# A change to a kernel

A Trainium2 kernel in raw Bass. Each change is traced through the code before it is run; then its result is given, and at the end why.

## The inputs

From the reference program:

~~~python
kernel_name = 'mk_adj_resnorm_d2_adj_r2_97ec63'
~~~

The reference program's inputs, by name, type and shape:

~~~text
x: float32 [4096, 512]
adj: float32 [4096, 4096]
L0_gnn_key: float32 [4096, 512]
L0_gnn_value: float32 [4096, 512]
L0_gnn_Wq: float32 [512, 512]
L0_gnn_bq: float32 [512]
L0_gnn_Wk: float32 [512, 512]
L0_gnn_bk: float32 [512]
L0_gnn_Wv: float32 [512, 512]
L0_gnn_bv: float32 [512]
L0_gnn_Wm: float32 [512, 512]
L0_gnn_bm: float32 [512]
L1_gnn_W: float32 [512, 512]
L1_gnn_b: float32 [512]
~~~

## The kernel

This version passes the check below. Parts that the changes do not touch are left out, as marked.

~~~python
import concourse.bass as bass
from concourse import mybir
from contextlib import ExitStack
fp32 = mybir.dt.float32
f32r = mybir.dt.float32r
fp16 = mybir.dt.float16
bf16 = mybir.dt.bfloat16
u32 = mybir.dt.uint32
ALU = mybir.AluOpType
ACT = mybir.ActivationFunctionType
AX = mybir.AxisListType
HI, LO = 0, 1
PASSES = ((HI, HI), (LO, HI), (HI, LO))
# ... lines 14 to 32 left out
def attention_then_aggregation(nc, x, x_t, adj, key_t0, key_t1, value, wq, bq, wk, bk, wv, bv, wm_t, bm, w1, b1, out):
    N, D = x.shape
    P = 128
    KD = D // P
    NT = N // P
# ... lines 38 to 66 left out
    with ctx:
        ps = ctx.enter_context(nc.psum_tensor("ps", [P, 8, C], fp32))
# ... lines 69 to 130 left out
        with ExitStack() as second:
            Y = sb(second, "Y", [P, NT, 2, D], fp16)
# ... lines 133 to 149 left out
        AT = ((AT00, AT01), (AT10, AT11))
# ... lines 151 to 157 left out
        with ExitStack() as raw:
            wa = sb(raw, "wa", [P, KD, D], fp32)
            wb = sb(raw, "wb", [P, KD, D], fp32)
            wd = sb(raw, "wd", [P, KD, D], fp32)
            wc = sb(raw, "wc", [P, KD, D], fp32)
# ... lines 163 to 167 left out
        V = sb(body, "V", [P, 2, MT, D], fp16)
# ... lines 169 to 185 left out
        vraw = (wb, wc, wd, wa)
        prob = sb(body, "prob", [P, 2, HALF], fp32)
        Phl = sb(body, "Phl", [P, 2, 2, HALF], fp16)
        PT = sb(body, "PT", [P, 2, 2, MT, P], fp16)
# ... lines 190 to 192 left out
        with ExitStack() as turned_rows:
            x1T = sb(turned_rows, "x1T", [P, 2, KD, P], fp16)
# ... lines 195 to 200 left out
        x1hl = sb(body, "x1hl", [P, 2, D], fp16)
        Uhl = sb(body, "Uhl", [P, 2, D], fp16)
        UT = sb(body, "UT", [P, 2, 2, KD, P], fp16)
# ... lines 204 to 211 left out
        s_w = [sem("wq_wk_in%d" % e) for e in range(KD)]
        ch_in, vv_ld = s_w[0], s_w[1]
        s_wv, s_wm, s_bc, s_bm = sem("wv_in"), sem("wm_then_w1_in"), sem("bias_columns_in"), sem("bm_then_b1_in")
# ... lines 215 to 242 left out
        s_max, s_nb = sem("row_maximum"), sem("row_maximum_scaled")
        s_exp, s_keep = sem("exponentials_made"), sem("row_sum_kept")
        p_hi, p_lo = sem("prob_hi"), sem("prob_lo")
        ph_in = [sem("probT_hi_in%d" % b) for b in range(2)]
        pl_in = [sem("probT_lo_in%d" % b) for b in range(2)]
        p_use, o_mm = sem("probT_used"), sem("output_made")
        u_ev, u_mg = sem("first_half_copied"), sem("halves_merged")
        o_st = [sem("output_stored%d" % b) for b in range(2)]
        kv_ld, b_hi, b_lo = sem("second_half_in"), sem("second_half_hi"), sem("second_half_lo")
        v1_st = sem("second_values_stored")
        vp_in = [sem("vp_in%d" % c) for c in range(MC)]
        m_step, m_w = sem("merge_step"), sem("merge_maximum_and_weights")
        u_hi, u_lo = sem("merged_hi"), sem("merged_lo")
        uh_in = [sem("mergedT_hi_in%d" % b) for b in range(2)]
        ul_in = [sem("mergedT_lo_in%d" % b) for b in range(2)]
        z_mm, s_z, xb = sem("z_made"), sem("z_out"), sem("bias_added")
        r_step = sem("row_deviation_step")
        w_mx, w_hi, w_lo, w_turned = sem("w1_maximum"), sem("w1_hi"), sem("w1_lo"), sem("w1_turned")
        x1_full, x1_hi, x1_lo = sem("x1_normalised"), sem("x1_hi"), sem("x1_lo")
        x1t_in, y_mm = sem("x1T_in"), sem("y_made")
        y_hi, y_lo, y_st = sem("y_hi"), sem("y_lo"), sem("y_stored")
        y_ld = [(key_in[c], 32) for c in range(MC)] + [(v_in[c], 32) for c in range(2)] + [(sem("y_loaded6"), 16)]
        y_cp, yf_st, ts_st = sem("y_copied"), sem("y_copy_stored"), sem("signed_sums_stored")
        yp_in = [sem("y_copy_in%d" % b) for b in range(2)]
        ts_ld = [sem("signed_sums_loaded%d" % c) for c in range(3)]
        at_in = [[sem("adj_pair%d_tile%d_in" % (h, k)) for k in range(2)] for h in range(2)]
        f_mm, f_out = sem("aggregate_made"), sem("aggregate_out")
        t_rec, t_sub = sem("y_joined"), sem("signed_sums_made")
        t_hi2, t_lo2 = sem("signed_sums_hi"), sem("signed_sums_lo")
        s_prod, s_cp, s_comb, c_step = sem("product_made"), sem("product_copied"), sem("adj_sum_made"), sem("block_sum_step")
        zf_in = [sem("x1_tile_in%d" % k) for k in range(2)]
        f_step, f_res = sem("output_deviation_step"), sem("result_made")
        out_st = [sem("result_stored%d" % k) for k in range(2)]
        BT = 4
        BS, BU, BZ, BY = 0, 4, 6, 7
        def scale_bank(k):
            return k % 4
        SCALE_AT = {(0, 1): S_X[1], (0, 3): S_W, (2, 2): S_V, (5, 2): S_K}
        for G in range(2, NG):
            SCALE_AT[G - 1, 0] = S_X[G]
        def turned(k):
            return k + 1 if k < S_T else k
        def steps(k):
            return 3 * k + sum(1 for q in S_X if q < k) - (1 if k > S_T else 0)
        MAXIMA_MADE = {S_A: 1, S_W: 2, S_V: 3, S_K: 4, S_T: 6, S_K2: 7, S_V2: 8, S_1: 9}
        MAXIMA, SPLIT = 4, NT // 2
        VALUE_HIGH = {2: (0,), 3: (1,), 4: (2,), 5: (3,)}
        VALUE_LOW = {3: (0,), 4: (1,), 5: (2,), 6: (3,)}
        def place(p, k):
            return 2 * p + (k if p < PLAIN else 1 - k)
        def before(b, j):
            return (0, j) if b == 1 else (1, j - 1)
        with nc.Block() as block:
            @block.sync
            def _(sp):
                for e in range(KD):
                    sp.dma_start(wa[:, e, :], wq[e * P:(e + 1) * P, :]).then_inc(s_w[e], 16)
                    sp.dma_start(wb[:, e, :], wk[e * P:(e + 1) * P, :]).then_inc(s_w[e], 16)
                with nc.allow_non_contiguous_dma(reason="three bias vectors, once"):
                    for n, b in enumerate((bq, bk, bv)):
                        sp.dma_start(bcol[:, n, :], b.rearrange("(k p) -> p k", p=P)).then_inc(s_bc, 16)
                def rows_in(G):
                    wait(sp, xt_lo, G - 2)
                    sp.dma_start(xraw[:, G % 3, :, :], x_t[G, :, :, :]).then_inc(xr_in[G % 3], 16)
                sp.dma_start(wd[:, :, :], wm_t.rearrange("(e p) o -> p e o", p=P)).then_inc(s_wm, 16)
                sp.dma_start(wc[:, :, :], wv.rearrange("(e p) d -> p e d", p=P)).then_inc(s_wv, 16)
                rows_in(0)
                sp.dma_start(bias_o[:, :], bm.rearrange("(a n) -> a n", a=1).to_broadcast([P, D])).then_inc(s_bm, 16)
                for G in range(1, NG):
                    rows_in(G)
                def load_t(g, n):
                    wait(sp, t_lo, g)
                    sp.dma_start(t_in[:, :], t_dram[n, :, :]).then_inc(t_ld, 16)
                def load_x(n, b):
                    sp.dma_start(x_in[:, b, :], x[bass.ds(n * P, P), :]).then_inc(x_ld[b], 16)
                def load_x_again(n, b):
                    wait(sp, s_z, n - 1)
                    load_x(n, b)
                def store_adj(g, n, b, j, half):
                    wait(sp, o_mm, g - 1)
                    sp.wait_ge(adj_in[b], 16 * (j + 1))
                    sp.dma_start(adj_bf[bass.ds(n * P, P), half * HALF:(half + 1) * HALF], adjh[:, b, :])\
                      .then_inc(ab_st[b], 16)
                def scales_made():
                    sp.wait_ge(s_sig, 4)
                def turn_prob(g, b):
                    if not isinstance(g, int):
                        sp.to_reg(g + 1)
                    scales_made()
                    sp.wait_ge(p_hi, g + 1)
                    sp.dma_start_transpose(PT[:, b, HI, :, :], Phl[:, b, HI, :]).then_inc(ph_in[b], 16)
                    scales_made()
                    sp.wait_ge(p_lo, g + 1)
                    sp.dma_start_transpose(PT[:, b, LO, :, :], Phl[:, b, LO, :]).then_inc(pl_in[b], 16)
                def store_first(g, n, b):
                    sp.wait_ge(u_ev, g + 1)
                    sp.dma_start(o_dram[bass.ds(n * P, P), :], z_out[:, b, :]).then_inc(o_st[b], 16)
                def load_chunk(u, b, c):
                    sp.wait_ge(kv_mx, 2 * MC + u)
                    if b == 0:
                        src = key_t1[bass.ds(c * TC, TC), :, :, :].rearrange("m p k n -> p m (k n)")
                    else:
                        src = value[bass.ds(HALF + c * C, C), :].rearrange("(k p) d -> p k d", p=P)
                    sp.dma_start(kv_chunk[:, :, :], src).then_inc(ch_in, 16)
                def load_key(i):
                    wait(sp, b_lo, 2 * i - 1)
                    sp.dma_start(kv_in[:, :], key_t1[bass.ds(i, 1), :, :, :].rearrange("a p k n -> p (a k n)")).then_inc(kv_ld, 16)
                def load_value(i):
                    wait(sp, b_lo, 2 * i)
                    sp.dma_start(vv_in[:, :], value[bass.ds(HALF + i * P, P), :]).then_inc(vv_ld, 16)
                def store_value(i):
                    sp.wait_ge(b_lo, 2 * i + 2)
                    sp.dma_start(vp_dram[:, :, i, :], vvhl[:, :, :]).then_inc(v1_st, 16)
                def first_step(g, b, j, chunk=None, tile=None):
                    nb, nj = 1 - b, j + b
                    load_t(g + 2, (g + 2) % NT if isinstance(g, int) else g + 2)
                    wait(sp, s_c, g)
                    load_x(g + 1, nb)
                    store_adj(g, g, b, j, 0)
                    if chunk is not None:
                        load_chunk(2 * chunk + b, b, chunk)
                    turn_prob(g, b)
                    if isinstance(g, int) and g == 2:
# ... lines 366 to 413 left out
                def load_o(g, n, b):
                    wait(sp, u_lo, g - NT - 1)
# ... lines 416 to 419 left out
                def turn_x1(n):
                    if not isinstance(n, int):
                        sp.to_reg(n)
                    scales_made()
                    sp.wait_ge(x1_hi, n + 1)
                    wait(sp, y_mm, n)
                    sp.dma_start_transpose(x1T[:, HI, :, :], x1hl[:, HI, :]).then_inc(x1t_in, 16)
                    scales_made()
                    sp.wait_ge(x1_lo, n + 1)
                    sp.dma_start_transpose(x1T[:, LO, :, :], x1hl[:, LO, :]).then_inc(x1t_in, 16)
# ... lines 430 to 432 left out
                def turn_merged(g, b):
                    scales_made()
                    sp.wait_ge(u_hi, g - NT + 1)
                    wait(sp, z_mm, g - NT - 1)
                    sp.dma_start_transpose(UT[:, b, HI, :, :], Uhl[:, HI, :]).then_inc(uh_in[b], 16)
                    scales_made()
                    sp.wait_ge(u_lo, g - NT + 1)
                    sp.dma_start_transpose(UT[:, b, LO, :, :], Uhl[:, LO, :]).then_inc(ul_in[b], 16)
# ... lines 441 to 457 left out
                def second_step(n, b, j, merged, rows, products, copied=False, sums=False, copies=False):
# ... lines 459 to 465 left out
                    if copies:
                        if isinstance(n, int) and n == NT - NP + TC:
                            sp.wait_ge(yf_st, 16 * NP)
                        load_copy(n - NP - TC, b)
                    if isinstance(n, int) and n == NT - 1:
                        for k in range(2):
                            sp.wait_ge(ab_st[k], 16 * (NT // 2 + NP // 2 + 1))
                        sp.wait_ge(p_lo, g)
                        for part in range(PARTS):
                            adj_part(0, 0, part)
                        sp.wait_ge(ph_in[0], 16 * NT)
                        sp.wait_ge(pl_in[0], 16 * NT)
                        for part in range(2):
                            adj_part(0, 1, part)
                    turn_prob(g, b)
                    if rows:
                        turn_x1(n - 3)
                        store_x1(n - 3, 1 - b)
                    if products:
                        store_y(n - 4)
                    if copied:
                        store_copy(n - 4, b)
                    if isinstance(n, int) and n == NT - 1:
                        load_x_again(n, b)
                    if merged:
                        turn_merged(g - 1, 1 - b)
                    if sums:
                        store_sums(n - NP - TC - 1)
                load_t(NT + 2, 2)
                store_adj(NT, 0, 0, NT // 2, 1)
                sp.wait_ge(v1_st, 16 * MT)
                for c in range(MC - 1):
                    load_second_values(c)
                turn_prob(NT, 0)
                load_second_values(MC - 1)
                store_first(NT - 1, NT - 1, 1)
                for b in range(2):
                    sp.wait_ge(o_st[b], 16 * (NT // 2))
                load_o(NT, 0, 0)
                second_step(1, 1, NT // 2, True, False, False)
                second_step(2, 0, NT // 2 + 1, True, False, False)
                for s in (HI, LO):
                    scales_made()
                    sp.wait_ge(w_lo, 1)
                    sp.dma_start_transpose(W1T[:, s, :, :, :].rearrange("p o k n -> p (o k) n"),
                                           w1hl[:, s, :, :].rearrange("p o e -> p (o e)")).then_inc(w_turned, 16)
                second_step(3, 1, NT // 2 + 1, True, True, False)
                FIRST = NP + TC
                with sp.Fori(2, FIRST // 2) as i:
                    for b in range(2):
                        second_step(2 * i + b, b, NT // 2 + i, True, True, True, copied=True)
                second_step(FIRST, 0, NT // 2 + FIRST // 2, True, True, True, copies=True)
                second_step(FIRST + 1, 1, NT // 2 + FIRST // 2, True, True, True, copies=True, sums=True)
                with sp.Fori(FIRST // 2 + 1, NT // 2 - 1) as i:
                    for b in range(2):
                        second_step(2 * i + b, b, NT // 2 + i, True, True, True, copies=True, sums=True)
                second_step(NT - 2, 0, NT - 1, True, True, True, copies=True, sums=True)
                second_step(NT - 1, 1, NT - 1, True, True, True, sums=True)
                last = 2 * NT - 1
                turn_x1(NT - 3)
                store_x1(NT - 3, 1)
                for part in range(2, PARTS):
                    adj_part(0, 1, part)
                turn_merged(last, 1)
                sp.wait_ge(p_lo, 2 * NT)
                for part in range(PARTS):
                    adj_part(1, 0, part)
                turn_x1(NT - 2)
                store_x1(NT - 2, 0)
                sp.wait_ge(y_st, 16 * (NT - TC))
                sp.dma_start(b1_rep[:, :], b1.rearrange("(a n) -> a n", a=1).to_broadcast([P, D])).then_inc(s_bm, 16)
                turn_x1(NT - 1)
                store_x1(NT - 1, 1)
                sp.wait_ge(ph_in[1], 16 * NT)
                sp.wait_ge(pl_in[1], 16 * NT)
                for part in range(PARTS):
                    adj_part(1, 1, part)
                def load_row(p, k):
                    t = p + NP * k
                    if p > 0:
                        sp.wait_ge(f_step, (ROOT_STEPS + 3) * place(p - 1, k) + 1)
                    sp.dma_start(zf[:, k, :], x1_dram[t * P:(t + 1) * P, :]).then_inc(zf_in[k], 16)
                for b in range(2):
                    sp.wait_ge(ab_st[b], 16 * NT)
                    sp.wait_ge(o_st[b], 16 * NT)
                for k in range(2):
                    load_row(0, k)
                for p in range(NP):
                    if p + 2 < NP:
                        q = p - PLAIN
                        if q < 0:
                            sp.wait_ge(f_mm, 2 * (p + 1))
                        else:
                            sp.wait_ge(s_prod, 7 * q + 6)
                            sp.wait_ge(s_comb, 4 * (q + 1))
                        for k in range(2):
                            adj_tile(p + 2, k)
                    if p + 1 < NP:
                        for k in range(2):
                            load_row(p + 1, k)
                for k in (1, 0):
                    t = NP - 1 + NP * k
                    sp.wait_ge(f_res, place(NP - 1, k) + 1)
                    sp.dma_start(out[t * P:(t + 1) * P, :], y[:, k, :]).then_inc(last_st, 16)
                sp.wait_ge(last_st, 32)
                for k in range(2):
                    sp.wait_ge(out_st[k], 16 * (NP - 1))
            @block.gpsimd
            def _(pool):
                nc.gpsimd.memset(ident[:, :], 0.0).then_inc(s_const, 1)
                nc.gpsimd.memset(ones[:, :], 1.0).then_inc(s_const, 1)
                pool.wait_ge(s_const, 2)
                nc.gpsimd.affine_select(out=ident[:, :], in_=ident[:, :], compare_op=ALU.not_equal, fill=1.0,
                                        base=0, pattern=[[-1, P]], channel_multiplier=1).then_inc(s_const, 1)
                def load_values(q):
                    if q == 0:
                        pool.wait_ge(s_wlo, 2 * KD)
                        pool.wait_ge(s_wgh, KD)
                    elif q == 1:
                        pool.wait_ge(s_wlo, 2 * KD + 1)
                    elif q == 2:
                        pool.wait_ge(s_wmc, 1)
                        pool.wait_ge(s_wgp, 2 * KD - 1)
                    else:
                        pool.wait_ge(s_wlo, 2 * KD)
                        pool.wait_ge(s_wgp, 4 * KD - 2)
                    pool.dma_start(vraw[q][:, :, :], value[q * C:(q + 1) * C, :].rearrange("(k p) d -> p k d", p=P))\
                        .then_inc(v_in[q], 16)
                def load_keys(q):
                    pool.dma_start(keyn[:, q, :, :], key_t0[q, :, :, :]).then_inc(key_in[q], 16)
# ... lines 596 to 611 left out
                pool.wait_ge(s_wv, 16)
# ... lines 613 to 660 left out
                pool.wait_ge(x1t_in, 32 * (NT - 1))
                for c in (2, 3):
                    load_y(c)
                pool.wait_ge(x1t_in, 32 * NT)
                for c in range(2):
                    load_sums(c, Ta[:, 4 * c:4 * c + 4, :, :, :])
                pool.wait_ge(y_mm, NT)
# ... lines 668 to 674 left out
            def _(pe):
# ... lines 676 to 687 left out
                for e in range(1, KD):
                    pe.wait_ge(s_wlo, 2 * (e + 1))
                    for d in range(KD):
                        for q, (u, w) in enumerate(PASSES):
                            last = nc.tensor.matmul(ps[:, d, :], wq_s[:, u, e, d * P:(d + 1) * P], wk_s[:, w, e, :],
                                                    start=False, stop=(e == KD - 1 and q == 2))
                        if e == KD - 1:
                            last.then_inc(s_amm, 1)
# ... lines 696 to 702 left out
                for d in range(KD):
                    pe.wait_ge(s_araw, d + 1)
                    for e in range(KD):
                        for q, (u, w) in enumerate(PASSES):
                            last = nc.tensor.matmul(ps[:, d, :], wv_s[:, u, e, d * P:(d + 1) * P], wmT_s[:, w, e, :],
# ... lines 708 to 717 left out
                    last.then_inc(s_vmm, 1)
                def queries(G, e):
# ... lines 720 to 734 left out
                    for s, m in PASSES:
                        for k in range(KD):
                            last = nc.tensor.matmul(ps[:, BT + e, :], Aq[:, m, k, e * P:(e + 1) * P], xT[:, b, s, k, :],
                                                    start=(n == 0), stop=(n == 3 * KD - 1))
                            n += 1
                    last.then_inc(t_mm, 1)
# ... lines 741 to 751 left out
                def scores(g, b, half):
                    pe.wait_ge(t_lo, g + 1)
                    KT = KT1 if half else KT0
                    for c in range(MC):
# ... lines 756 to 759 left out
                        for s, m in PASSES:
                            for k in range(KD):
                                last = nc.tensor.matmul(ps[:, BS + c, :], thl[:, b, s, k * P:(k + 1) * P],
# ... lines 763 to 765 left out
                        last.then_inc(s_mm, 1)
                def weigh(g, b, j):
# ... lines 768 to 774 left out
                    for m in range(MT):
# ... lines 776 to 779 left out
                        for q, (s, v) in enumerate(PASSES):
                            last = nc.tensor.matmul(ps[:, BU + b, :], PT[:, b, s, m, :], V[:, v, m, :],
                                                    start=(m == 0 and q == 0), stop=(m == MT - 1 and q == 2))
                        if m % TC == TC - 1:
                            last.then_inc(o_mm, 1) if m == MT - 1 else last.then_inc(p_use, 1)
# ... lines 785 to 790 left out
                def project(g, b, j):
                    pe.wait_ge(uh_in[b], 16 * (j - NT // 2 + 1))
                    pe.wait_ge(ul_in[b], 16 * (j - NT // 2 + 1))
                    wait(pe, s_z, g - NT)
                    n = 0
                    for s, m in PASSES:
                        for k in range(KD):
                            last = nc.tensor.matmul(ps[:, BZ, :], UT[:, b, s, k, :], Wvm[:, m, k, :],
                                                    start=(n == 0), stop=(n == 3 * KD - 1))
                            n += 1
                    last.then_inc(z_mm, 1)
                def rows_product(n):
                    pe.wait_ge(x1t_in, 32 * (n + 1))
# ... lines 804 to 807 left out
                    for s, m in PASSES:
                        for k in range(KD):
                            last = nc.tensor.matmul(ps[:, BY, :].rearrange("p (o n) -> p o n", n=P), x1T[:, s, k, :],
                                                    W1T[:, m, :, k, :], start=(q == 0), stop=(q == 3 * KD - 1))
                            q += 1
                    last.then_inc(y_mm, 1)
# ... lines 814 to 865 left out
                def aggregate(p, k, m0, m1):
# ... lines 867 to 869 left out
                    for m in range(m0, m1):
# ... lines 871 to 875 left out
                        for s in (HI, LO):
                            last = nc.tensor.matmul(ps[:, bank, :], AT[p % 2][k][:, m, :], Y[:, m, s, :],
                                                    start=(m == 0 and s == HI), stop=(m == NT - 1 and s == LO))
                    if m1 == NT:
                        last.then_inc(f_mm, 1)
# ... lines 881 to 902 left out
                def product(bank, left, right):
                    for m in range(NP):
                        last = nc.tensor.matmul(ps[:, bank, :].rearrange("p (s d) -> p s d", s=2), left(m), right(m),
                                                start=(m == 0), stop=(m == NP - 1))
                    last.then_inc(s_prod, 1)
# ... lines 908 to 915 left out
                def adj_sum(i):
                    return lambda m: (S12, S34)[i // 2][:, i % 2, m * P:(m + 1) * P]
                def seven(q, h, turn):
                    def read(step):
                        if not isinstance(q, int) or q > 0:
                            pe.wait_ge(c_step, 11 * (q - 1) + step)
                    def plain_out(bank):
                        if isinstance(q, int) and q == 0:
                            pe.wait_ge(f_out, bank + 1)
                    pe.wait_ge(at_in[h][0], 16 * (turn + PARTS))
                    if not isinstance(q, int) or q > 0:
                        pe.wait_ge(s_cp, q)
                    plain_out(0)
                    product(0, adj_block(h, 0, 0), upper(0))
                    read(1)
                    plain_out(1)
                    product(1, adj_block(h, 0, 1), lower(0))
                    pe.wait_ge(s_comb, 4 * q + 1)
                    if isinstance(q, int) and q == 0:
                        for c in range(3):
                            pe.wait_ge(ts_ld[c], 16)
                        pe.wait_ge(t_lo2, NP)
                    read(4)
                    plain_out(2)
                    product(2, adj_sum(0), signed(0))
                    pe.wait_ge(s_comb, 4 * q + 2)
                    read(3)
                    plain_out(3)
                    product(3, adj_sum(1), signed(1))
                    pe.wait_ge(s_comb, 4 * q + 3)
                    read(7)
                    product(6, adj_sum(2), signed(2))
                    pe.wait_ge(at_in[h][1], 16 * (turn + PARTS))
                    read(8)
                    product(5, adj_block(h, 1, 1), signed(3))
                    pe.wait_ge(s_comb, 4 * q + 4)
                    read(10)
                    product(4, adj_sum(3), lower(1))
                for p in range(PLAIN, PLAIN + 2):
                    seven(p - PLAIN, p % 2, p // 2)
                with pe.Fori(2, NP // 2) as i:
                    for h in range(2):
                        seven(2 * i + h - PLAIN, h, i)
            @block.scalar
            def _(act):
                def rows_squares(G):
                    act.wait_ge(xr_in[G % 3], 16 * (G // 3 + 1))
                    wait(act, x_sq, G)
                    into = (tq[:, 1, :, :] if G < 3 else squares[:, :, :]).rearrange("p k d -> p (k d)")
                    nc.scalar.activation(into, xraw[:, G % 3, :, :].rearrange("p k d -> p (k d)"), ACT.Square,
                                         accum_out=xsq[:, G:G + 1]).then_inc(x_sq, 1)
                def rows_high(G):
                    act.wait_ge(s_scaled, S_X[G] + 1)
                    wait(act, t_mm, KD * (G - 1))
                    nc.scalar.activation(xT[:, G % 2, HI, :, :].rearrange("p k d -> p (k d)"),
                                         xraw[:, G % 3, :, :].rearrange("p k d -> p (k d)"),
                                         ACT.Copy, scale=up[:, S_X[G]:S_X[G] + 1]).then_inc(xt_hi, 1)
                for e in range(KD):
                    act.wait_ge(s_w[e], 32)
                    nc.scalar.activation(wq_s[:, HI, e, :], wa[:, e, :], ACT.Copy).then_inc(s_whi, 1)
                    nc.scalar.activation(wk_s[:, HI, e, :], wb[:, e, :], ACT.Copy).then_inc(s_whi, 1)
                act.wait_ge(s_wm, 16)
                nc.scalar.activation(wmT_s[:, HI, :, :].rearrange("p k d -> p (k d)"), wd[:, :, :].rearrange("p k d -> p (k d)"),
                                     ACT.Copy).then_inc(s_mhi, 1)
                act.wait_ge(s_wv, 16)
                nc.scalar.activation(wv_s[:, HI, :, :].rearrange("p k d -> p (k d)"), wc[:, :, :].rearrange("p k d -> p (k d)"),
                                     ACT.Copy).then_inc(s_whi, 1)
                for d in range(KD):
                    act.wait_ge(s_amm, d + 1)
                    nc.scalar.activation(araw[:, d, :], ps[:, d, :], ACT.Copy, scale=SCALE).then_inc(s_araw, 1)
                rows_squares(0)
                act.wait_ge(s_scaled, S_A + 1)
                nc.scalar.activation(Aq[:, HI, :, :].rearrange("p k d -> p (k d)"), araw[:, :, :].rearrange("p k d -> p (k d)"),
                                     ACT.Copy, scale=up[:, S_A:S_A + 1]).then_inc(s_ahi, 1)
                rows_high(0)
                def wvm_out(d):
                    act.wait_ge(s_vmm, d + 1)
                    nc.scalar.activation(wvm_raw[:, d, :], ps[:, d, :], ACT.Copy).then_inc(s_vraw, 1)
                for d in range(2):
                    wvm_out(d)
                rows_squares(1)
                for d in range(2, KD):
                    wvm_out(d)
                def t_out(G, e):
                    b = G % 2
                    act.wait_ge(t_mm, KD * G + e + 1)
                    if G >= 2:
                        act.wait_ge(t_st[b], 16 * (G // 2))
                    if e == 0:
                        act.wait_ge(s_xa, G + 1)
                    if G == 1 and e == 0:
                        act.wait_ge(x_sq, 3)
                    nc.scalar.activation(tq[:, b, :, e * P:(e + 1) * P],
                                         ps[:, BT + e, :].rearrange("p (j n) -> p j n", n=P),
                                         ACT.Identity, bias=bq_k[:, e, :], scale=dxa[:, G:G + 1]).then_inc(t_ev, 1)
                def key_high(q):
                    act.wait_ge(key_in[q], 16)
                    act.wait_ge(v_lo, MC)
                    act.wait_ge(s_scaled, S_K + 1)
                    nc.scalar.activation(KT0[:, HI, :, q * C:(q + 1) * C], keyn[:, q, :, :],
                                         ACT.Copy, scale=up[:, S_K:S_K + 1]).then_inc(k_hi, 1)
                def value_high(q):
                    act.wait_ge(v_in[q], 16)
                    act.wait_ge(s_scaled, S_V + 1)
                    nc.scalar.activation(V[:, HI, q * TC:(q + 1) * TC, :].rearrange("p k d -> p (k d)"),
                                         vraw[q][:, :, :].rearrange("p k d -> p (k d)"),
                                         ACT.Copy, scale=up[:, S_V:S_V + 1]).then_inc(v_hi, 1)
                def t_high(g, b):
                    act.wait_ge(t_ld, 16 * (g + 1))
                    wait(act, s_mm, MC * (g - 1))
                    nc.scalar.activation(thl[:, b, HI, :], t_in[:, :], ACT.Copy, scale=up[:, S_T:S_T + 1]).then_inc(t_hi, 1)
                for G in range(NG):
                    if G + 1 < NG:
                        rows_high(G + 1)
# ... lines 1030 to 1086 left out
                def merged_high(g, b, j):
                    act.wait_ge(u_mg, g - NT + 1)
                    pb, pj = before(b, j)
                    if not isinstance(g, int) or g > NT:
                        act.wait_ge(uh_in[pb], 16 * (pj - NT // 2 + 1))
                    wait(act, u_lo, g - NT)
                    nc.scalar.activation(Uhl[:, HI, :], o_in[:, b, :], ACT.Copy).then_inc(u_hi, 1)
# ... lines 1094 to 1107 left out
                def x1_high(n, b):
                    act.wait_ge(x1_full, n + 1)
                    wait(act, x1t_in, 32 * n)
                    nc.scalar.activation(x1hl[:, HI, :], z_out[:, b, :], ACT.Copy, scale=X_UP).then_inc(x1_hi, 1)
                def y_high(n):
                    act.wait_ge(y_mm, n + 1)
                    wait(act, y_st, 16 * n)
                    nc.scalar.activation(Yst[:, HI, :], ps[:, BY, :], ACT.Copy, scale=Y_DOWN).then_inc(y_hi, 1)
                def y_copy(n, b, kept):
                    act.wait_ge(y_mm, n + 1)
# ... lines 1118 to 1127 left out
                def last_y_high(n):
                    act.wait_ge(y_mm, n + 1)
# ... lines 1130 to 1132 left out
                        magnitude(g, b, c)
                        if merge and c == 1:
                            weights(g - 1, 1 - b)
                    if nxt:
                        t_high(g + 2, b)
                    exponentials(g, b, 1)
                    prob_high(g, b, j)
                    if rows:
                        x1_high(g - NT - 3, 1 - b)
                    if copy:
                        y_copy(g - NT - 4, b, kept)
                    if products:
                        y_high(g - NT - 4)
                    if sums:
                        sums_high(g - NT - NP - TC - 1)
                    if merge:
                        pb, pj = before(b, j)
                        merged_high(g - 1, pb, pj)
                first_step(0, 0, 0, False, True)
                first_step(1, 1, 0, False, True)
                first_step(2, 0, 1, False, True)
                copy_first(0, 0, 0)
                copy_first(1, 1, 0)
                first_step(3, 1, 1, True, True)
                with act.Fori(2, SPLIT // 2) as i:
                    for b in range(2):
                        first_step(2 * i + b, b, i, True, True)
                for b in range(2):
                    first_step(SPLIT + b, b, SPLIT // 2, True, True, b)
                with act.Fori(SPLIT // 2 + 1, NT // 2) as i:
                    for b in range(2):
                        first_step(2 * i + b, b, i, True, True, 2 * i + b - SPLIT)
                second_step(NT, 0, NT // 2, False, True, False, False)
                copy_first(NT - 1, 1, NT // 2 - 1)
                second_step(NT + 1, 1, NT // 2, True, True, False, False)
                act.wait_ge(s_scaled, S_1 + 1)
                nc.scalar.activation(w1hl[:, HI, :, :].rearrange("p k d -> p (k d)"),
                                     w1_raw[:, :, :].rearrange("p k d -> p (k d)"),
                                     ACT.Copy, scale=up[:, S_1:S_1 + 1]).then_inc(w_hi, 1)
                second_step(NT + 2, 0, NT // 2 + 1, True, True, False, False)
                second_step(NT + 3, 1, NT // 2 + 1, True, True, True, False)
                for b in range(2):
                    second_step(NT + 4 + b, b, NT // 2 + 2, True, True, True, True, copy=True)
                FIRST = NP + TC
                with act.Fori(3, FIRST // 2) as i:
                    for b in range(2):
                        second_step(NT + 2 * i + b, b, NT // 2 + i, True, True, True, True, copy=True)
                for b in range(2):
                    second_step(NT + FIRST + b, b, (NT + FIRST) // 2, True, True, True, True, copy=True, kept=True, sums=b == 1)
                with act.Fori(FIRST // 2 + 1, NT // 2 - 1) as i:
                    for b in range(2):
                        second_step(NT + 2 * i + b, b, NT // 2 + i, True, True, True, True, copy=True, kept=True, sums=True)
                second_step(2 * NT - 2, 0, NT - 1, True, False, True, True, copy=True, kept=True, sums=True)
                second_step(2 * NT - 1, 1, NT - 1, True, False, True, True, sums=True)
                def signed_high(m):
                    act.wait_ge(t_sub, 4 * (m + 1))
                    nc.scalar.activation((Ta, Tb)[m // PT2][:, m % PT2, :, HI, :], Tf[:, m % 2, :, :], ACT.Copy).then_inc(t_hi2, 1)
                weights(2 * NT - 1, 1)
                x1_high(NT - 3, 1)
                merged_high(2 * NT - 1, 1, NT - 1)
                last_y_high(NT - 4)
                x1_high(NT - 2, 0)
                last_y_high(NT - 3)
                x1_high(NT - 1, 1)
                last_y_high(NT - 2)
                for b in range(2):
                    act.wait_ge(o_st[b], 16 * NT)
                for m in range(EARLY, EARLY + 2):
                    signed_high(m)
                last_y_high(NT - 1)
                for m in range(EARLY + 2, NP):
                    signed_high(m)
                def copy_first_product(q):
                    act.wait_ge(s_prod, 7 * q + 1)
                    if not isinstance(q, int) or q > 0:
                        act.wait_ge(c_step, 11 * (q - 1) + 3)
                    nc.scalar.activation(p1[:, :], ps[:, 0, :], ACT.Copy).then_inc(s_cp, 1)
                for q in range(2):
                    copy_first_product(q)
                with act.Fori(2, NP - PLAIN) as q:
                    copy_first_product(q)
            @block.vector
            def _(dve):
                def raw_split(weight, raw, e, count):
                    dve.wait_ge(s_whi, count)
                    nc.vector.tensor_tensor(weight[:, LO, e, :], raw[:, e, :], weight[:, HI, e, :].bitcast(fp32),
                                            ALU.subtract).then_inc(s_wlo, 1)
                for e in range(KD):
                    raw_split(wq_s, wa, e, 2 * e + 1)
                    raw_split(wk_s, wb, e, 2 * e + 2)
                dve.wait_ge(s_bc, 48)
                nc.vector.tensor_tensor(bb[:, :], bcol[:, 0, :], bcol[:, 1, :], ALU.mult).then_inc(s_bb, 1)
                nc.vector.tensor_scalar(weighed[:, 0, :], wb[:, 0, :], bcol[:, 0, 0:1], None, ALU.mult).then_inc(s_wgh, 1)
                for e in range(1, KD):
                    dve.wait_ge(s_wgh, e)
                    nc.vector.scalar_tensor_tensor(out=weighed[:, 0, :], in0=wb[:, e, :], scalar=bcol[:, 0, e:e + 1],
                                                   in1=weighed[:, 0, :], op0=ALU.mult, op1=ALU.add).then_inc(s_wgh, 1)
                dve.wait_ge(s_mhi, 1)
                nc.vector.tensor_tensor(wmT_s[:, LO, :, :].rearrange("p k d -> p (k d)"), wd[:, :, :].rearrange("p k d -> p (k d)"),
                                        wmT_s[:, HI, :, :].rearrange("p k d -> p (k d)").bitcast(fp32),
                                        ALU.subtract).then_inc(s_wmc, 1)
                dve.wait_ge(s_whi, 2 * KD + 1)
                nc.vector.tensor_tensor(wv_s[:, LO, :, :].rearrange("p k d -> p (k d)"), wc[:, :, :].rearrange("p k d -> p (k d)"),
                                        wv_s[:, HI, :, :].rearrange("p k d -> p (k d)").bitcast(fp32),
                                        ALU.subtract).then_inc(s_wlo, 1)
                def chunk_maximum(count, src, column):
                    dve.wait_ge(count, 16)
                    nc.vector.tensor_reduce(mcol[:, column:column + 1], src.rearrange("p k d -> p (k d)"), AX.X, ALU.max,
                                            apply_absolute_value=True).then_inc(kv_mx, 1)
                def key_maximum(q):
                    chunk_maximum(key_in[q], keyn[:, q, :, :], q)
                def value_maximum(q):
                    chunk_maximum(v_in[q], vraw[q][:, :, :], MC + q)
                def scale_square(k, columns, ready, count):
                    dve.wait_ge(ready, count)
                    nc.vector.tensor_reduce(mx[:, k:k + 1], columns, AX.X, ALU.max, apply_absolute_value=True)\
                             .then_inc(s_mx, 1)
                    dve.wait_ge(s_mx, MAXIMA_MADE[k])
                    spread(mx[:, k:k + 1])
                def spread(column):
                    nc.vector.tensor_scalar(gsq[:, :], ones[:, :], column, 2.0 ** -30, ALU.mult, ALU.max).then_inc(s_gsq, 1)
# ... lines 1254 to 1294 left out
                def rows_low(G):
                    dve.wait_ge(xt_hi, G + 1)
                    nc.vector.scalar_tensor_tensor(out=xT[:, G % 2, LO, :, :].rearrange("p k d -> p (k d)"),
# ... lines 1298 to 1301 left out
                def key_low(q):
                    dve.wait_ge(k_hi, q + 1)
                    nc.vector.scalar_tensor_tensor(out=KT0[:, LO, :, q * C:(q + 1) * C], in0=keyn[:, q, :, :],
                                                   scalar=up[:, S_K:S_K + 1], in1=KT0[:, HI, :, q * C:(q + 1) * C],
                                                   op0=ALU.mult, op1=ALU.subtract).then_inc(k_lo, 1)
                def value_low(q):
                    dve.wait_ge(v_hi, q + 1)
                    nc.vector.scalar_tensor_tensor(out=V[:, LO, q * TC:(q + 1) * TC, :].rearrange("p k d -> p (k d)"),
# ... lines 1310 to 1313 left out
                def t_low(g, b):
                    dve.wait_ge(t_hi, g + 1)
                    nc.vector.scalar_tensor_tensor(out=thl[:, b, LO, :], in0=t_in[:, :], scalar=up[:, S_T:S_T + 1],
# ... lines 1317 to 1325 left out
                nc.vector.scalar_tensor_tensor(out=Aq[:, LO, :, :].rearrange("p k d -> p (k d)"),
# ... lines 1327 to 1344 left out
                for G in range(NG):
# ... lines 1346 to 1352 left out
                    if G == 2:
# ... lines 1354 to 1356 left out
                        nc.vector.scalar_tensor_tensor(out=Wvm[:, LO, :, :].rearrange("p k d -> p (k d)"),
# ... lines 1358 to 1454 left out
                def prob_low(g, b, n, j, half):
                    dve.wait_ge(p_hi, g + 1)
                    wait(dve, pl_in[b], 16 * j)
                    nc.vector.scalar_tensor_tensor(out=Phl[:, b, LO, :], in0=prob[:, b, :], scalar=P_SCALE,
                                                   in1=Phl[:, b, HI, :], op0=ALU.mult, op1=ALU.subtract).then_inc(p_lo, 1)
                    nc.vector.tensor_copy(row_sum[:, bass.ds(n, 1), half], rsum[:, b:b + 1]).then_inc(s_keep, 1)
                def second_lows(i):
                    dve.wait_ge(b_hi, 2 * i + 1)
                    nc.vector.scalar_tensor_tensor(out=KT1[:, LO, :, bass.ds(i * P, P)],
# ... lines 1464 to 1467 left out
                    nc.vector.scalar_tensor_tensor(out=vvhl[:, LO, :], in0=vv_in[:, :], scalar=up[:, S_V2:S_V2 + 1],
# ... lines 1469 to 1505 left out
                def merged_low(g, b, j):
                    k = g - NT
                    dve.wait_ge(u_hi, k + 1)
                    pb, pj = before(b, j)
                    if not isinstance(g, int) or g > NT:
                        dve.wait_ge(ul_in[pb], 16 * (pj - NT // 2 + 1))
                    nc.vector.tensor_tensor(Uhl[:, LO, :], o_in[:, b, :], Uhl[:, HI, :], ALU.subtract).then_inc(u_lo, 1)
                def z_made(g, b, j):
                    k = g - NT
                    dve.wait_ge(z_mm, k + 1)
# ... lines 1516 to 1543 left out
                def x1_low(n, b):
                    dve.wait_ge(x1_hi, n + 1)
                    nc.vector.scalar_tensor_tensor(out=x1hl[:, LO, :], in0=z_out[:, b, :], scalar=X_UP, in1=x1hl[:, HI, :],
                                                   op0=ALU.mult, op1=ALU.subtract).then_inc(x1_lo, 1)
                def y_low(n):
                    dve.wait_ge(y_hi, n + 1)
                    nc.vector.scalar_tensor_tensor(out=Yst[:, LO, :], in0=ps[:, BY, :], scalar=Y_DOWN, in1=Yst[:, HI, :],
# ... lines 1551 to 1564 left out
                def sums_low(p):
                    dve.wait_ge(t_hi2, p + 1)
                    nc.vector.tensor_tensor(Tehl[:, :, LO, :], Te[:, :, :], Tehl[:, :, HI, :], ALU.subtract).then_inc(t_lo2, 1)
                def last_y_low(n):
                    dve.wait_ge(y_hi, n + 1)
                    nc.vector.scalar_tensor_tensor(out=Y[:, n, LO, :], in0=ps[:, BY, :], scalar=Y_DOWN, in1=Y[:, n, HI, :],
# ... lines 1571 to 1698 left out
                nc.vector.scalar_tensor_tensor(out=w1hl[:, LO, :, :].rearrange("p k d -> p (k d)"),
# ... lines 1700 to 1721 left out
                last = 2 * NT - 1
                z_made(last - 2, 1, NT - 2)
                pick_maxima(last, 1, NT - 1)
                pick_sums(last, 1, NT - 1)
                row(NT - 3, 1)
                x1_low(NT - 3, 1)
                merge_weights(last, 1, NT - 1)
                merge(last, 1)
                merged_low(last, 1, NT - 1)
                add_bias(1, NT - 1)
                last_y_low(NT - 4)
                z_made(last - 1, 0, NT - 1)
# ... lines 1734 to 1736 left out
                z_made(last, 1, NT - 1)
# ... lines 1738 to 1740 left out
                def joined(m):
                    b = m % 2
                    for k in range(2):
# ... lines 1744 to 1748 left out
                        nc.vector.tensor_tensor(Yr[:, b, k, :], Y[:, n, HI, :], Y[:, n, LO, :], ALU.add).then_inc(t_rec, 1)
# ... lines 1750 to 1754 left out
                def signed_low(m):
                    dve.wait_ge(t_hi2, m + 1)
                    nc.vector.tensor_tensor(Tb[:, m - PT2, :, LO, :], Tf[:, m % 2, :, :], Tb[:, m - PT2, :, HI, :],
                                            ALU.subtract).then_inc(t_lo2, 1)
                dve.wait_ge(y_mm, NT)
# ... lines 1760 to 1954 left out
~~~

## The check

Each version is built for the chip and then run in the instruction-level simulator with its race detector on. The run must end, and the outputs must be finite and agree with the reference within bounds. A version can fail by a data race, a semaphore race, a deadlock, NaN or inf, wrong values, a read of memory that it has not written, or a refusal by the build. The simulator fills memory that was never written with NaN and refuses most reads of bytes that still belong to an earlier tile.

## Change 1, to the kernel above

~~~diff
--- before.py
+++ after.py
@@ -521,20 +521,15 @@
                         second_step(2 * i + b, b, NT // 2 + i, True, True, True, copies=True, sums=True)
                 second_step(NT - 2, 0, NT - 1, True, True, True, copies=True, sums=True)
                 second_step(NT - 1, 1, NT - 1, True, True, True, sums=True)
-                last = 2 * NT - 1
-                turn_x1(NT - 3)
                 store_x1(NT - 3, 1)
                 for part in range(2, PARTS):
                     adj_part(0, 1, part)
-                turn_merged(last, 1)
                 sp.wait_ge(p_lo, 2 * NT)
                 for part in range(PARTS):
                     adj_part(1, 0, part)
-                turn_x1(NT - 2)
                 store_x1(NT - 2, 0)
                 sp.wait_ge(y_st, 16 * (NT - TC))
                 sp.dma_start(b1_rep[:, :], b1.rearrange("(a n) -> a n", a=1).to_broadcast([P, D])).then_inc(s_bm, 16)
-                turn_x1(NT - 1)
                 store_x1(NT - 1, 1)
                 sp.wait_ge(ph_in[1], 16 * NT)
                 sp.wait_ge(pl_in[1], 16 * NT)
@@ -1187,13 +1182,31 @@
                 def signed_high(m):
                     act.wait_ge(t_sub, 4 * (m + 1))
                     nc.scalar.activation((Ta, Tb)[m // PT2][:, m % PT2, :, HI, :], Tf[:, m % 2, :, :], ACT.Copy).then_inc(t_hi2, 1)
+                def turn_x1(n, s):
+                    if s == HI:
+                        act.wait_ge(x1_hi, n + 1)
+                        act.wait_ge(y_mm, n)
+                    else:
+                        act.wait_ge(x1_lo, n + 1)
+                    act.dma_start_transpose(x1T[:, s, :, :], x1hl[:, s, :]).then_inc(x1t_in, 16)
                 weights(2 * NT - 1, 1)
                 x1_high(NT - 3, 1)
+                turn_x1(NT - 3, HI)
+                turn_x1(NT - 3, LO)
                 merged_high(2 * NT - 1, 1, NT - 1)
+                act.wait_ge(u_hi, NT)
+                act.wait_ge(z_mm, NT - 2)
+                act.dma_start_transpose(UT[:, 1, HI, :, :], Uhl[:, HI, :]).then_inc(uh_in[1], 16)
+                act.wait_ge(u_lo, NT)
+                act.dma_start_transpose(UT[:, 1, LO, :, :], Uhl[:, LO, :]).then_inc(ul_in[1], 16)
                 last_y_high(NT - 4)
                 x1_high(NT - 2, 0)
+                turn_x1(NT - 2, HI)
+                turn_x1(NT - 2, LO)
                 last_y_high(NT - 3)
                 x1_high(NT - 1, 1)
+                turn_x1(NT - 1, HI)
+                turn_x1(NT - 1, LO)
                 last_y_high(NT - 2)
                 for b in range(2):
                     act.wait_ge(o_st[b], 16 * NT)
~~~

### Trace

**Step 1. The hunks.**
- Hunk 1, sync block: drops `last = 2 * NT - 1`, `turn_x1(NT-3)`, `turn_merged(last, 1)`, `turn_x1(NT-2)` and `turn_x1(NT-1)`. The stores, `adj_part` calls and `b1_rep` load stay. Touched: x1hl, x1T, Uhl, UT[1], x1t_in, uh_in[1], ul_in[1].
- Hunk 2, scalar block: adds a local `turn_x1(n, s)` and calls for NT-3, NT-2 and NT-1, plus two transposes of Uhl into UT[:, 1], all issued from the scalar queue with the same semaphores. The `scales_made()` waits are not copied.

**Step 2. Are all increments still there?** Each removed `turn_x1` gave x1t_in 32. Each HI/LO pair on the scalar queue also gives 32, so the total stays 32·NT. The `pool.wait_ge(x1t_in, 32 * (NT - 1))`, `pool.wait_ge(x1t_in, 32 * NT)` and `rows_product` waits are reachable. The removed `turn_merged(last, 1)` gave uh_in[1] and ul_in[1] 16 each, and so do the new lines. The name `last` has no later printed use in the sync block.

**Step 3. x1 transposes, operand order.** For n = NT-3, `x1_high(NT-3, 1)` writes x1hl HI and increments x1_hi to NT-2. `act.wait_ge(x1_hi, n + 1)` waits for exactly NT-2, so the DMA does not rest on issue order. `act.wait_ge(y_mm, n)` waits for NT-3, meaning `rows_product(NT-4)` has finished reading x1T. LO waits x1_lo at NT-2, made by `x1_low(NT-3, 1)`, and it sits behind the same y_mm wait. For n = NT-1 the values are x1_hi NT, y_mm NT-1 and x1_lo NT. The next overwrite of x1hl, `x1_high(NT-2, 0)`, waits `x1t_in` at 32·(NT-2), both transposes of NT-3 complete. `x1_low` follows through x1_hi.

**Step 4. Merged transposes.** `merged_high(last)` raises u_hi to NT, which the DMA waits for. `act.wait_ge(z_mm, NT - 2)` equals the old g-NT-1 with g = 2NT-1. It means the project of 2NT-3 is done, which is the last reader of UT[1]. LO waits u_lo NT from `merged_low(last, 1, NT - 1)`. No later write of Uhl is printed. Both waits have the old values.

**Step 5. Can a wait on a shared counter be met by increments from two queues?** x1t_in: the sync queue's last contribution is now n = NT-4, raising it to 32·(NT-3). The scalar queue passes `wait(act, x1t_in, 32 * n)` with n = NT-3 inside `x1_high` before it issues its first increment. The old DMAs have therefore fully landed, and a partial count of 16 cannot be confused.

uh_in[1]: `merged_high(2NT-2)` has pb, pj = (1, NT-2) and waits 16·(NT/2-1), all sync-queue increments. ul_in[1]: `merged_low` of the same g waits the same count, and the scalar queue sees that through u_lo NT. The hand-over is ordered for all three.

**Step 6. Does the scalar queue wait for something behind itself?**
- First stop: x1_lo NT-2. The vector block runs `row(NT-3, 1)` and `x1_low(NT-3, 1)` before `merge_weights(last, ...)`. Its x1_hi comes from the preceding scalar instruction, and `weights` is already issued.
- y_mm NT-3 needs `rows_product(NT-4)`, fed by the sync queue's `turn_x1(n - 3)` in `second_step(NT - 1, ...)`, which stays.
- u_lo NT needs `merge(last, 1)` and `merged_low`, both ahead of `last_y_low(NT - 4)` on the vector queue. `merged_low` also needs ul_in[0], from the retained `turn_merged(g-1, ...)`.
- Second group, n = NT-2: y_mm NT-2 needs `rows_product(NT-3)`, whose input was issued above. `last_y_high(NT - 4)` is already issued, so the vector block can reach `last_y_low(NT - 4)`.
- x1_lo NT-1 comes from left-out vector lines 1734–1736. A cycle would need `last_y_low(NT-3)` ahead of `x1_low(NT-2)` there. Those lines are unseen; the scalar order `x1_high(NT-2)`, `last_y_high(NT-3)` was unchanged and gives no sign of it.
- Third group, n = NT-1: y_mm NT-1 needs `rows_product(NT-2)`, after `last_y_high(NT-3)` has been issued. `project(last)` has its UT inputs issued earlier. No cycle among the printed lines.

**Step 7. Did remaining sync work rely on the removed waits?** `store_x1(NT-3, 1)` formerly followed a wait on x1_hi, and so on the normalised row. Its body is in lines 416–419, left out. Whether it waits x1_full itself is not visible; those lines have room for a wait, as in `store_first`.

The other tail work has explicit gates: `sp.wait_ge(p_lo, 2 * NT)`, `y_st`, `ph_in[1]`, `pl_in[1]`, `ab_st` and `o_st`. `adj_part(0, 1, part)` for parts 2 onward follows parts 0 and 1, which were issued after the gates in `second_step(NT-1)`. What its later parts overlay is left out. The removed `scales_made()` waits concern s_sig ≥ 4, reached long before through the scale uses.

**Step 8. Is the transposing queue legal?** x1hl is fp16 in and SBUF out, with 128 partitions and the same shapes as before. The Trainium skill, DMA: Bandwidth & Descriptors, allows a plain DMA transpose from SP or ACT with a 2-byte dtype. Legal.

**Step 9. Two transposing streams.** Every printed transpose was on the sync queue before. The same page warns that transposes issued from SP and from ACT, in flight together, can silently corrupt both destinations, and that the later stream must wait for the earlier stream's full count.

The sync queue's own `turn_prob` and `turn_merged` transposes are one group. `turn_merged(2NT-2, 0)` is sync work after `turn_x1(NT-4)`. The scalar queue's first transpose waits only for x1 and y_mm counts, so nothing printed orders these two streams.

`adj_part` fills the transposed adjacency AT, and if it transposes too, the overlap is longer; its body is left out. On the chip this is a real hazard. It is not two accesses to the same bytes: x1T, UT[0] and AT are different destinations. A detector working on bytes and semaphores has nothing to report there, and nothing printed shows the simulator modelling the crossbar.

**Step 10. Weighing.** Byte-level order, counts and progress all close on printed lines. Two doubts remain: the unseen body of `store_x1`, and the crossbar hazard, which would show only if the simulator checks it. The riskiest new access is the scalar-queue transpose into x1T, closed by `act.wait_ge(y_mm, n)`, with the counter hand-over closed by `wait(act, x1t_in, 32 * n)`. The forecast is that the version should pass the stated check, with the cross-stream hazard on hardware as the chief reservation.

Verdict before the run: it passes the check (chance of passing: 64 in 100).

### Result

The version failed with a data race.

~~~text
RaceCondition: Serialization hazard (transpose DMA then transpose DMA): the earlier instruction completes at semaphore $237 >= 64 and engine Activation has only waited for $237 >= 32 when the current instruction issues; two descriptor streams (different issuing engines or SWDGE queues) may have crossbar transposes in flight at the same time. On trn2 both complete with status ok while whole source rows can land in the wrong columns of both destinations. Make that engine wait for the value the earlier instruction completes at, its full completion count: a smaller count, or waiting only until the earlier instruction has issued, is not enough.
Earlier instruction:
I-1180 :  SP DmaTransposeAnt out=[dt.bfloat16@AT01_set+3072:[[4096, 128], [128, 8], [1, 128]]] in=[dt.bfloat16@adj_bf_set+8391680:[[4096, 128], [1, 1024]]] tile_src_rows=16 tile_src_cols=128  update:S[adj_pair0_tile1_in]+=16
Current instruction:
I-6550 : ACT DmaTransposeAnt wait:S[y_made]>=29 out=[dt.float16@x1T_set:[[1024, 128], [128, 4], [1, 128]]] in=[dt.float16@x1hl_set:[[1024, 128], [1, 512]]] tile_src_rows=16 tile_src_cols=128  update:S[x1T_in]+=16
~~~

## Trying a fix

Step 9 found it. I-1180, likely from `adj_part(0, 1, part)`, finishes at `adj_pair0_tile1_in` 64; Activation knew 32 when I-6550, the scalar `turn_x1(NT - 3, HI)` (y_made 29), issued. A repair that keeps the moved transposes on the scalar queue, in the old transpose order, needs full-count hand-overs both ways; keeping that order avoids new dependence cycles.

~~~diff
--- before.py
+++ after.py
@@ -522,13 +522,18 @@
                 second_step(NT - 2, 0, NT - 1, True, True, True, copies=True, sums=True)
                 second_step(NT - 1, 1, NT - 1, True, True, True, sums=True)
+                sp.wait_ge(x1t_in, 32 * (NT - 2))
                 store_x1(NT - 3, 1)
                 for part in range(2, PARTS):
                     adj_part(0, 1, part)
+                sp.wait_ge(uh_in[1], 16 * (NT // 2))
+                sp.wait_ge(ul_in[1], 16 * (NT // 2))
                 sp.wait_ge(p_lo, 2 * NT)
                 for part in range(PARTS):
                     adj_part(1, 0, part)
+                sp.wait_ge(x1t_in, 32 * (NT - 1))
                 store_x1(NT - 2, 0)
                 sp.wait_ge(y_st, 16 * (NT - TC))
                 sp.dma_start(b1_rep[:, :], b1.rearrange("(a n) -> a n", a=1).to_broadcast([P, D])).then_inc(s_bm, 16)
+                sp.wait_ge(x1t_in, 32 * NT)
                 store_x1(NT - 1, 1)
                 sp.wait_ge(ph_in[1], 16 * NT)
@@ -1192,4 +1197,10 @@
                 weights(2 * NT - 1, 1)
                 x1_high(NT - 3, 1)
+                act.wait_ge(at_in[0][0], 16 * PARTS)
+                act.wait_ge(at_in[0][1], 32)
+                act.wait_ge(ph_in[1], 16 * NT)
+                act.wait_ge(pl_in[1], 16 * NT)
+                act.wait_ge(uh_in[0], 16 * (NT // 2))
+                act.wait_ge(ul_in[0], 16 * (NT // 2))
                 turn_x1(NT - 3, HI)
                 turn_x1(NT - 3, LO)
@@ -1197,4 +1208,5 @@
                 act.wait_ge(u_hi, NT)
                 act.wait_ge(z_mm, NT - 2)
+                act.wait_ge(at_in[0][1], 16 * PARTS)
                 act.dma_start_transpose(UT[:, 1, HI, :, :], Uhl[:, HI, :]).then_inc(uh_in[1], 16)
                 act.wait_ge(u_lo, NT)
@@ -1202,4 +1214,5 @@
                 last_y_high(NT - 4)
                 x1_high(NT - 2, 0)
+                act.wait_ge(at_in[1][0], 16 * PARTS)
                 turn_x1(NT - 2, HI)
                 turn_x1(NT - 2, LO)
~~~

Each change of transposing queue now waits for full counts, in the order the passing kernel used on one queue. The waits before the stores also restore the normalised-row gate. Later increments of `x1t_in` and `at_in` come after the counted ones or after the wait. The new risk is a cycle through left-out lines, such as a gate in `adj_part` or the vector order near `x1_low(NT - 2, 0)`; the preserved order makes that unlikely. Chance of passing: 82 in 100.

The patched version passed the check.

The run confirms that the full-count hand-overs remove the reported hazard and build no deadlock; the patched version was not run on a chip. The patch cures the fault and keeps all eight moved transposes on the scalar queue. It gives up the overlap of the two queues' transposes, and the scalar queue's later work now also waits behind SP's adjacency parts. No run tested any hand-over alone. "Likely from `adj_part(0, 1, part)`" and the risks in the forecast rest on left-out lines.

## Why change 1 failed

The deciding rule is in the message, and the Trainium skill's page "DMA: Bandwidth & Descriptors" states it too: the later transposing stream's first transpose must wait for the earlier stream's full completion count. Before the change, every printed transpose was issued from `sp`, so they formed one stream, and that single queue protected them. The same page says what can happen on a chip: both destinations can be silently corrupted, with status ok.

The trace in hindsight. Step 9 went wrong, at its conclusion. It found the hazard and the page's rule, then set the finding aside because x1T, UT[0] and AT are different destinations: "A detector working on bytes and semaphores has nothing to report there". That the check covers only shared bytes was assumed. The hazard concerns the shared crossbar, and the message shows that the check enforces the ordering.

The printed code already gave a pair to check without `adj_part`: `turn_merged(g - 1, 1 - b)` in the final `second_step` issues `sp.dma_start_transpose` into UT[0], and no printed scalar wait before the first ACT transpose asks for the last counts of `uh_in[0]` or `ul_in[0]`. That pair is not the one reported, and left-out lines could still order it.

Step 8's "Legal" holds for one transpose alone. Step 10 forecast a pass with the hazard as a reservation for hardware. Its claim that order, counts and progress "all close on printed lines" was too strong, since step 6 had left the vector order in lines 1734–1736 unseen. It also called the scalar-queue transpose into x1T closed by `act.wait_ge(y_mm, n)`; that wait orders the bytes of x1T, not the two streams. The doubt about `store_x1` was neither confirmed nor refuted: the patched version puts a wait on `x1t_in` before each of those stores.

To carry over. When a change moves some DMA transposes from the SP queue to the ACT queue, check that the ACT stream's first transpose waits for the full completion count of every SP transpose that may be in flight, and that SP transposes issued later wait for the ACT ones, at every later change of queue too, even where the destinations are disjoint.
